# A change to a kernel

A Trainium2 kernel in Tile for eight cores. Each change is traced through the code before it is run; then its result is given, and at the end why.

## The inputs

From the reference program:

~~~python
kernel_name = 'mk_decoder_postln_d1_seqx_r4_b1d858'
~~~

The reference program's inputs, by name, type and shape, before any split over the cores:

~~~text
x: bfloat16 [4, 512, 512]
ctx_1024: bfloat16 [4, 512, 256]
L0_attn_W_in: bfloat16 [512, 2048]
L0_attn_conv_kernel: bfloat16 [1024, 1, 4]
L0_attn_conv_bias: bfloat16 [1024]
L0_attn_W_x: bfloat16 [1024, 160]
L0_attn_W_dt: bfloat16 [128, 1024]
L0_attn_b_dt: bfloat16 [1024]
L0_attn_W_out: bfloat16 [1024, 512]
L0_attn_A_log: bfloat16 [1024, 16]
L0_attn_D: bfloat16 [1024]
L0_xattn_Wq: bfloat16 [128, 256]
L0_xattn_bq: bfloat16 [128]
L0_xattn_Wk: bfloat16 [128, 256]
L0_xattn_bk: bfloat16 [128]
L0_ffn_weight: bfloat16 [512, 512]
L0_ffn_bias: bfloat16 [512]
~~~

## The kernel

This version passes the check below. Lines that stand in the diff are not repeated here, as marked.

~~~python
import numpy as np
from concourse import mybir
import concourse.bass as bass
from concourse.replica_groups import CoreAddress, logical_to_physical_core_id, get_dma_mask_from_physical
A = mybir.AluOpType
F = mybir.ActivationFunctionType
AX = mybir.AxisListType
POOL = mybir.EngineType.Pool
BF = mybir.dt.bfloat16
F32 = mybir.dt.float32
MAGIC = 12582912.0
BIG = 1e30
def input_shard_spec():
# ... lines 14 to 19 stand in the diff
    me = logical_to_physical_core_id(arm.logical, arm.node_id_4)
    to = logical_to_physical_core_id(base + target_rank, arm.node_id_4)
    peer = CoreAddress.from_physical(to)
    return dict(pid=peer.pnc, routing_id=peer.rid), get_dma_mask_from_physical(me, to)
def low(mask, n):
    out = c = 0
    for b in range(16):
        if mask >> b & 1 and c < n:
            out |= 1 << b
            c += 1
    return out
def kernel(tc, ins, outs):
# ... lines 32 to 78 stand in the diff
        SP.dma_start(out=wq[:, 0, :], in_=ins["L0_xattn_Wq"][:, :])
        SP.dma_start(out=wq[:, 1, :], in_=ins["L0_xattn_Wk"][:, :])
        bqk = cp.tile([128, 2], BF, name="bqk")
        SP.dma_start(out=bqk[:, 0:1], in_=ins["L0_xattn_bq"].rearrange("(p o) -> p o", o=1))
        SP.dma_start(out=bqk[:, 1:2], in_=ins["L0_xattn_bk"].rearrange("(p o) -> p o", o=1))
        fw = cp.tile([128, 4, 512], BF, name="fw")
# ... lines 85 to 207 stand in the diff
                wsc = cp.tile([128, 4], F32, name="wsc")
# ... lines 209 to 219 stand in the diff
                    for kd in range(4):
                        T.transpose(tp[:, kd * 128:kd * 128 + 128], wqz[:, a, kd * 128:kd * 128 + 128], idn[:])
# ... lines 222 to 228 stand in the diff
                for c in range(2):
                    tp = ps1("gen", BF, 1024)
                    for a in range(4):
                        T.transpose(tp[:, a * 128:a * 128 + 128], c_sb[:, a, c * 128:c * 128 + 128], idn[:])
                    for w in range(2):
                        T.transpose(tp[:, 512 + w * 128:640 + w * 128], wq[:, w, c * 128:c * 128 + 128], idn[:])
                    S.activation(ctxT[:, c, :], tp[:, 0:512], F.Copy)
                    V.tensor_copy(wqT[:, c, :, :], tp[:, 512:768].rearrange("p (w d) -> p w d", w=2))
                for w in range(2):
                    qp = ps1("gen")
                    for c in range(2):
                        T.matmul(qp[:], wqT[:, c, w, :], ctxT[:, c, :], start=(c == 0), stop=(c == 1))
                    S.activation(qk[:, w, :], qp[:], F.Identity, bias=bqf[:, w:w + 1])
            def attn_prep_b(m):
                ep = ps1("gen")
                T.matmul(ep[:], qk[:, 0, m * 128:m * 128 + 128], qk[:, 1, :], start=True, stop=True)
                nm = wp.tile([128, 1], F32, name="nm")
                V.tensor_reduce(nm[:], ep[:], AX.X, A.max, negate=True)
                pe = wp.tile([128, 512], BF, name="pe")
                sm = wp.tile([128, 1], F32, name="sm")
                S.activation(pe[:], ep[:], F.Exp, bias=nm[:, 0:1], accum_out=sm[:, 0:1])
                rs = wp.tile([128, 1], F32, name="rs")
                V.reciprocal(rs[:], sm[:])
                pn = wp.tile([128, 512], BF, name="pn")
                V.tensor_scalar(pn[:], pe[:], rs[:, 0:1], None, A.mult)
                tp = ps1("gen", BF, 1024)
# ... lines 255 to 370 stand in the diff
~~~

## The check

Each version is built for the chip and then run in the instruction-level simulator with its race detector on. The run must end, and the outputs must be finite and agree with the reference within bounds. A version can fail by a data race, a semaphore race, a deadlock, NaN or inf, wrong values, a read of memory that it has not written, or a refusal by the build. The simulator fills memory that was never written with NaN and refuses most reads of bytes that still belong to an earlier tile. Tile gives a tile its slot at its first write; tiles of one tag take their slots in the order in which the code first writes them, while other ready work may be reordered; a deadlock over slots is found when the kernel is built. The race detector takes semaphore waits and drains, with what follows from them, as order. Queue order serves between TensorE's matmuls and transposes, except in the row-tile case below; on another engine it does not order a compute instruction's write after an earlier compute instruction's read, whatever the distance. It also counts as data races, when nothing orders them, two engines on one PSUM bank and 32-partition quadrant, reads included; two matmuls from different row tiles of one tiling mode into one bank and quadrant; and two Pool instructions in which different Q7 cores both read or both write the same 16 partitions, the cores being counted from each operand's start partition. A wait on an engine's compute instruction covers its earlier compute instructions. Most reads of SBUF or PSUM bytes last written under another tensor's name are refused, padding included.

## Change 1, to the kernel above

~~~diff
--- before.py
+++ after.py
@@ -14,6 +14,14 @@
     return {
         "x": (("core_a", "core_b"), None, None),
         "ctx_1024": (("core_a", "core_b"), None, None),
+        "L0_attn_conv_kernel": ("hbm", None, None),
+        "L0_attn_conv_bias": ("hbm",),
+        "L0_attn_W_x": ("hbm", None),
+        "L0_attn_W_dt": (None, "hbm"),
+        "L0_attn_b_dt": ("hbm",),
+        "L0_attn_W_out": ("hbm", None),
+        "L0_attn_A_log": ("hbm", None),
+        "L0_attn_D": ("hbm",),
     }
 def route(arm, target_rank):
     base = arm.logical - arm.logical % 8
@@ -32,47 +40,41 @@
     nc = tc.nc
     V, S, G, T, SP = nc.vector, nc.scalar, nc.gpsimd, nc.tensor, nc.sync
     x, ctx = ins["x"], ins["ctx_1024"]
-    NJ, NN, H = 8, 16, 128
-    mask_np = np.zeros((8, 128, 1), np.float32)
-    mask_np[1::2] = 1.0
-    mask_d = nc.inline_tensor(mask_np)
+    NJ, NN = 4, 16
+    def pin(i):
+        return tc.keep_in_program_order(i)
     with tc.sbuf_pool(name="cst", bufs=1) as cp, tc.sbuf_pool(name="wrk", bufs=2) as wp, \
             tc.psum_pool(name="ps", bufs=1) as pp, tc.tile_pool(name="dr", bufs=1, space=bass.MemoryType.DRAM) as dp:
         def ps_d1(dt=F32, n=1024):
             return pp.tile([128, n], dt, name="d1", tag="d1", bufs=2)
         def ps1(tag, dt=F32, n=512):
             return pp.tile([128, n], dt, name=tag, tag=tag)
+        x_rows = cp.tile([128, 4, 512], BF, name="x_rows", tag="sxr")
+        w_in = cp.tile([128, 4, 2, 512], BF, name="w_in", tag="swin")
+        X = x[0].rearrange("(a p) h -> p a h", p=128)
+        W = ins["L0_attn_W_in"].rearrange("(k p) (g e) -> p k g e", p=128, g=2)
+        S.dma_start(out=x_rows[:, 0:2, :], in_=X[:, 0:2, :])
         pid = SP.partition_id()
         half = pid % 2
-        x_rows = cp.tile([128, 2, 512], BF, name="x_rows")
-        x_halo = cp.tile([3, 512], BF, name="x_halo")
-        x_res = cp.tile([128, 2, 512], BF, name="x_res")
-        msk = cp.tile([128, 1], F32, name="msk")
-        w_in = cp.tile([128, 4, 2048], BF, name="w_in")
-        SP.dma_start(out=x_rows[:], in_=x[0, bass.ds(half * 256, 256), :].rearrange("(a p) h -> p a h", p=128))
-        SP.dma_start(out=x_halo[:], in_=x[0, bass.ds(half * 253, 3), :])
-        SP.dma_start(out=msk[:], in_=mask_d[bass.ds(pid, 1), :, :].rearrange("o p f -> p (o f)"))
-        W = ins["L0_attn_W_in"].rearrange("(k p) e -> p k e", p=128)
-        S.dma_start(out=w_in[:, 0:2, 0:1024], in_=W[:, 0:2, 0:1024])
-        S.dma_start(out=w_in[:, 2:4, 0:1024], in_=W[:, 2:4, 0:1024])
-        ck = cp.tile([128, 8, 4], BF, name="ck")
-        SP.dma_start(out=ck[:], in_=ins["L0_attn_conv_kernel"].rearrange("(p j) o k -> p j (o k)", j=8))
-        cb = cp.tile([128, 8], BF, name="cb")
-        SP.dma_start(out=cb[:], in_=ins["L0_attn_conv_bias"].rearrange("(p j) -> p j", j=8))
-        w_x = cp.tile([128, 8, 160], BF, name="w_x")
-        SP.dma_start(out=w_x[:], in_=ins["L0_attn_W_x"].rearrange("(p j) d -> p j d", j=8))
-        w_dt = cp.tile([128, 1024], BF, name="w_dt")
+        SP.dma_start(out=w_in[:, :, 0, :], in_=W[:, :, 0, bass.ds(half * 512, 512)])
+        ck = cp.tile([128, 4, 4], BF, name="ck")
+        S.dma_start(out=ck[:], in_=ins["L0_attn_conv_kernel"].rearrange("(p j) o k -> p j (o k)", j=4))
+        cb = cp.tile([128, 4], BF, name="cb")
+        S.dma_start(out=cb[:], in_=ins["L0_attn_conv_bias"].rearrange("(p j) -> p j", j=4))
+        w_x = cp.tile([128, 4, 160], BF, name="w_x")
+        S.dma_start(out=w_x[:], in_=ins["L0_attn_W_x"].rearrange("(p j) d -> p j d", j=4))
+        SP.dma_start(out=x_rows[:, 2:4, :], in_=X[:, 2:4, :])
+        SP.dma_start(out=w_in[:, :, 1, :], in_=W[:, :, 1, bass.ds(half * 512, 512)])
+        w_dt = cp.tile([128, 512], BF, name="w_dt")
         SP.dma_start(out=w_dt[:], in_=ins["L0_attn_W_dt"][:, :])
-        bdt = cp.tile([128, 8], BF, name="bdt")
-        SP.dma_start(out=bdt[:], in_=ins["L0_attn_b_dt"].rearrange("(p j) -> p j", j=8))
-        alog = cp.tile([128, 8, 16], BF, name="alog")
-        SP.dma_start(out=alog[:], in_=ins["L0_attn_A_log"].rearrange("(p j) n -> p j n", j=8))
-        dvec = cp.tile([128, 8], BF, name="dvec")
-        SP.dma_start(out=dvec[:], in_=ins["L0_attn_D"].rearrange("(p j) -> p j", j=8))
-        S.dma_start(out=w_in[:, :, 1024:2048], in_=W[:, :, 1024:2048])
-        w_out = cp.tile([128, 8, 512], BF, name="w_out")
-        SP.dma_start(out=w_out[:], in_=ins["L0_attn_W_out"].rearrange("(p j) h -> p j h", j=8))
-        SP.dma_start(out=x_res[:], in_=x[0, bass.ds(half * 256, 256), :].rearrange("(k a) h -> k a h", a=2))
+        bdt = cp.tile([1, 512], BF, name="bdt")
+        SP.dma_start(out=bdt[:], in_=ins["L0_attn_b_dt"].rearrange("(o e) -> o e", o=1))
+        alog = cp.tile([128, 4, 16], BF, name="alog")
+        SP.dma_start(out=alog[:], in_=ins["L0_attn_A_log"].rearrange("(p j) n -> p j n", j=4))
+        dvec = cp.tile([128, 4], BF, name="dvec")
+        SP.dma_start(out=dvec[:], in_=ins["L0_attn_D"].rearrange("(p j) -> p j", j=4))
+        w_out = cp.tile([128, 4, 512], BF, name="w_out")
+        SP.dma_start(out=w_out[:], in_=ins["L0_attn_W_out"].rearrange("(p j) h -> p j h", j=4))
         c_sb = cp.tile([128, 4, 256], BF, name="c_sb")
         SP.dma_start(out=c_sb[:], in_=ctx[0].rearrange("(a p) c -> p a c", p=128))
         wq = cp.tile([128, 2, 256], BF, name="wq")
@@ -85,123 +87,180 @@
         SP.dma_start(out=fw[:], in_=ins["L0_ffn_weight"].rearrange("(a p) d -> p a d", p=128))
         fb = cp.tile([128, 512], BF, name="fb")
         SP.dma_start(out=fb[:], in_=ins["L0_ffn_bias"][:].partition_broadcast(128))
+        x_res = cp.tile([128, 2, 512], BF, name="x_res")
+        XR = x[0].rearrange("(f k a) h -> k f a h", f=2, a=2)
+        for th in range(2):
+            SP.dma_start(out=x_res[:, th, :], in_=XR[:, th, bass.ds(half, 1), :].rearrange("k o h -> k (o h)"))
         idn = cp.tile([128, 128], BF, name="idn")
         G.memset(idn[:], 0.0)
         G.affine_select(out=idn[:], in_=idn[:], compare_op=A.not_equal, fill=1.0, base=0,
                         pattern=[[-1, 128]], channel_multiplier=1)
-        ones = cp.tile([16, 128], BF, name="ones")
+        ones = cp.tile([1, 256], BF, name="ones")
         V.memset(ones[:], 1.0)
-        zero = cp.tile([128, 16], BF, name="zero")
-        V.memset(zero[:], 0.0)
         gat = [nc.dram_tensor(f"gat{a}", [128, 8, 512], BF) for a in range(2)]
-        sin = [cp.tile([128, 16], BF, name=f"sin{j}") for j in range(NJ)]
-        sout = [cp.tile([128, 16], BF, name=f"sout{j}") for j in range(NJ)]
-        with tc.collective(replica_groups=[list(range(8))], shared_outs=[t[:] for t in sin] + [g_[:] for g_ in gat], sems=NJ + 2) as cc:
-            for arm in tc.SwitchCoreId([POOL], n=128):
-                r = arm.logical % 8
-                if r % 2 == 1:
-                    kw, m = route(arm, r - 1)
-                    for j in range(NJ):
-                        cc.remote_dma(sin[j][:], zero[:], remote_sem=cc.sems[j], dma_engine_mask=low(m, 4), **kw)
+        pdt = [cp.tile([128, 256], BF, name=f"pdt{t}") for t in range(2)]
+        rdt = [cp.tile([128, 256], BF, name=f"rdt{t}") for t in range(2)]
+        pbc = [cp.tile([32, 256], BF, name=f"pbc{t}") for t in range(2)]
+        rbc = [cp.tile([32, 256], BF, name=f"rbc{t}") for t in range(2)]
+        pyo = [cp.tile([128, 512], BF, name=f"pyo{t}") for t in range(2)]
+        ryo = [cp.tile([128, 512], BF, name=f"ryo{t}") for t in range(2)]
+        rcv = [t[:] for t in rdt + rbc + ryo + gat]
+        with tc.collective(replica_groups=[list(range(8))], shared_outs=rcv, sems=6) as cc:
+            xT = cp.tile([128, 4, 512], BF, name="xT", tag="sxT")
+            def x_transposes(th):
+                for kk in range(2):
+                    pt = ps_d1(BF, 2048)
+                    ptv = pt[:, 0:512].rearrange("p (k c) -> p k c", k=2)
+                    for k in range(2):
+                        for a in range(2):
+                            T.transpose(ptv[:, k, a * 128:a * 128 + 128], x_rows[:, th * 2 + a, (kk * 2 + k) * 128:(kk * 2 + k) * 128 + 128], idn[:])
+                    dst = xT[:, kk * 2:kk * 2 + 2, th * 256:th * 256 + 256]
+                    if kk:
+                        V.tensor_copy(dst, ptv)
+                    else:
+                        pin(S.activation(dst, ptv, F.Copy))
+            x_transposes(0)
+            diag = cp.tile([128, 4, 5, 128], BF, name="diag")
             for j in range(NJ):
-                cc.wait_inc(cc.sems[j], 4, acquire=[sin[j][:]])
-            xT = cp.tile([128, 4, 260], BF, name="xT")
-            pt = ps_d1(BF, 2048)
-            ptv = pt[:].rearrange("p (k c) -> p k c", k=4)
-            for k in range(4):
+                for k in range(4):
+                    G.tensor_scalar(diag[:, j, k, :], idn[:], ck[:, j, k:k + 1], None, A.mult)
+            cbf = cp.tile([128, 4], F32, name="cbf")
+            V.tensor_copy(cbf[:], cb[:])
+            hs = cp.tile([128, 4, 2, 2, 128], BF, name="hs")
+            hid = cp.tile([128, 4, 516], BF, name="hid", tag="shid")
+            V.memset(hid[:, :, 0:3], 0.0)
+            Wh = w_in[:, :, 0, :].rearrange("p k (e j) -> p k j e", j=4)
+            Wg = w_in[:, :, 1, :].rearrange("p k (e j) -> p k j e", j=4)
+            def head(th):
+                dt_ps = ps1("gen")
+                bc_ps = ps1("yp")
+                t0 = th * 256
+                op = pp.tile([128, 2, 512], F32, name="op", tag="op")
+                for j in range(NJ):
+                    hp = op[:, j % 2, 0:256]
+                    for k in range(4):
+                        T.matmul(hp, Wh[:, k, j, :], xT[:, k, t0:t0 + 256], start=(k == 0), stop=(k == 3))
+                    V.tensor_copy(hid[:, j, 3 + t0:259 + t0], hp)
+                    vp = ps_d1()
+                    for k in range(4):
+                        T.matmul(vp[:, 0:256], diag[:, j, k, :], hid[:, j, t0 + k:t0 + k + 256], start=(k == 0), stop=(k == 3))
+                    pin(S.activation(hs[:, j, th].rearrange("p a k -> p k a"), vp[:, 0:256].rearrange("p (k a) -> p k a", a=2),
+                                     F.Silu, bias=cbf[:, j:j + 1]))
+                    hsj = hs[:, j, th].rearrange("p a k -> p (a k)")
+                    T.matmul(dt_ps[:, 0:256], w_x[:, j, 0:128], hsj, start=(j == 0), stop=(j == NJ - 1))
+                    T.matmul(bc_ps[0:32, 0:256], w_x[:, j, 128:160], hsj, start=(j == 0), stop=(j == NJ - 1))
+                V.tensor_copy(pbc[th][:], bc_ps[0:32, 0:256])
+                V.tensor_copy(pdt[th][:], dt_ps[:, 0:256])
+                for arm in tc.SwitchCoreId([POOL], n=128):
+                    kw, m = route(arm, (arm.logical % 8) ^ 1)
+                    cc.remote_dma(rbc[th][:], pbc[th][:], remote_sem=cc.sems[th], dma_engine_mask=low(m, 2), **kw)
+                    cc.remote_dma(rdt[th][:], pdt[th][:], remote_sem=cc.sems[th], dma_engine_mask=low(m, 4), **kw)
+                cc.wait_inc(cc.sems[th], 6, acquire=[rdt[th][:], rbc[th][:]])
+            head(0)
+            x_transposes(1)
+            Gt = cp.tile([128, 4, 2, 2, 128], BF, name="Gt")
+            head(1)
+            for j in range(NJ):
+                gp = ps_d1()
+                for k in range(4):
+                    T.matmul(gp[:, 0:512], Wg[:, k, j, :], xT[:, k, :], start=(k == 0), stop=(k == 3))
+                pin(S.activation(Gt[:, j].rearrange("p f a k -> p f k a"),
+                                 gp[:, 0:512].rearrange("p (f k a) -> p f k a", f=2, a=2), F.Silu))
+            for j in range(NJ):
+                G.tensor_scalar(diag[:, j, 4, :], idn[:], dvec[:, j:j + 1], None, A.mult)
+            pin(S.preload_act_table_set("natural_log_exp_and_others"))
+            aneg = cp.tile([128, 4, 16], F32, name="aneg")
+            pin(S.activation(aneg[:], alog[:], F.Exp))
+            V.tensor_scalar(aneg[:], aneg[:], -1.0, None, A.mult)
+            d20 = cp.tile([128, 4, 16], F32, name="d20")
+            a20 = cp.tile([128, 4, 16], F32, name="a20")
+            dcat = [cp.tile([128, 4, 3, 128], F32, name=f"dcat{t}") for t in range(2)]
+            u = [cp.tile([128, 4, 2, 128], BF, name=f"u{t}") for t in range(2)]
+            uT = [cp.tile([128, 4, 128], BF, name=f"uT{t}") for t in range(2)]
+            Be = [cp.tile([128, 16, 128], BF, name=f"Be{t}") for t in range(2)]
+            Cb = [cp.tile([128, 2, 16, 128], BF, name=f"Cb{t}") for t in range(2)]
+            dB = [cp.tile([128, 16, 128], BF, name=f"dB{t}") for t in range(2)]
+            wu = [cp.tile([128, 4, 128], BF, name=f"wu{t}") for t in range(2)]
+            bcs = [cp.tile([32, 256], BF, name=f"bcs{t}") for t in range(2)]
+            bc_d = [dp.tile([3, 16, 128], BF, name=f"bc_d{t}") for t in range(2)]
+            def bc_forms(th):
+                V.tensor_tensor(bcs[th][:], pbc[th][:], rbc[th][:], A.add)
+                SP.dma_start(out=bc_d[th][1:3].rearrange("a n k -> n a k"), in_=bcs[th][16:32, :].rearrange("q (a k) -> q a k", a=2))
+                if th:
+                    SP.dma_start(out=bc_d[th][0], in_=bcs[th][0:16, 0:128])
+                    SP.dma_start(out=Be[th][:].rearrange("p n k -> p (n k)"),
+                                 in_=bc_d[th][0].rearrange("n k -> (n k)").partition_broadcast(128))
+                SP.dma_start(out=Cb[th][:].rearrange("p a n k -> p (a n k)"),
+                             in_=bc_d[th][1:3].rearrange("a n k -> (a n k)").partition_broadcast(128))
+                if not th:
+                    for c in range(2):
+                        bp = ps_d1()
+                        for n in range(8):
+                            T.matmul(bp[:, n * 128:n * 128 + 128], idn[0:32, c * 8 + n:c * 8 + n + 1].to_broadcast([32, 128]),
+                                     bcs[th][:, 0:128], start=True, stop=True)
+                        dst = Be[th][:, c * 8:c * 8 + 8, :].rearrange("p n k -> p (n k)")
+                        if c:
+                            S.activation(dst, bp[:], F.Copy)
+                        else:
+                            V.tensor_copy(dst, bp[:])
+                tp = ps1("yp", BF, 1024)
                 for a in range(2):
-                    T.transpose(ptv[:, k, a * 128:a * 128 + 128], x_rows[:, a, k * 128:k * 128 + 128], idn[:])
-                T.transpose(ptv[:, k, 256:259], x_halo[:, k * 128:k * 128 + 128], idn[0:3, 0:3])
-            V.tensor_scalar(xT[:, :, 0:3], ptv[:, :, 256:259], msk[:, 0:1], None, A.mult)
-            V.tensor_copy(xT[:, 0:2, 3:259], ptv[:, 0:2, 0:256])
-            S.activation(xT[:, 2:4, 3:259], ptv[:, 2:4, 0:256], F.Copy)
-            diag = cp.tile([128, 8, 5, 128], BF, name="diag")
-            for j in range(NJ):
-                for k in range(4):
-                    V.tensor_scalar(diag[:, j, k, :], idn[:], ck[:, j, k:k + 1], None, A.mult)
-                G.tensor_scalar(diag[:, j, 4, :], idn[:], dvec[:, j:j + 1], None, A.mult)
-            cbf = cp.tile([128, 8], F32, name="cbf")
-            V.tensor_copy(cbf[:], cb[:])
-            bdtf = cp.tile([128, 8], F32, name="bdtf")
-            V.tensor_copy(bdtf[:], bdt[:])
-            hs = cp.tile([128, 8, 256], BF, name="hs")
-            hid = cp.tile([128, 8, 260], BF, name="hid", tag="hid")
-            dt_ps = ps1("op0")
-            bc_ps = ps1("op1")
-            Wh = w_in[:, :, 0:1024].rearrange("p k (e j) -> p k j e", j=8)
-            Wg = w_in[:, :, 1024:2048].rearrange("p k (e j) -> p k j e", j=8)
-            for j in range(NJ):
-                hp = ps1("gen" if j % 2 else "yp")
-                for k in range(4):
-                    T.matmul(hp[:, 0:259], Wh[:, k, j, :], xT[:, k, 0:259], start=(k == 0), stop=(k == 3))
-                V.tensor_copy(hid[:, j, 0:259], hp[:, 0:259])
-                vp = ps_d1()
-                for k in range(4):
-                    T.matmul(vp[:, 0:256], diag[:, j, k, :], hid[:, j, k:k + 256], start=(k == 0), stop=(k == 3))
-                S.activation(hs[:, j, :].rearrange("p (a k) -> p k a", a=2), vp[:, 0:256].rearrange("p (k a) -> p k a", a=2),
-                             F.Silu, bias=cbf[:, j:j + 1])
-                T.matmul(dt_ps[:, 0:256], w_x[:, j, 0:128], hs[:, j, :], start=(j == 0), stop=(j == NJ - 1))
-                T.matmul(bc_ps[0:32, 0:256], w_x[:, j, 128:160], hs[:, j, :], start=(j == 0), stop=(j == NJ - 1))
-            dtT = cp.tile([128, 256], BF, name="dtT")
-            V.tensor_copy(dtT[:], dt_ps[:, 0:256])
-            bc = cp.tile([32, 256], BF, name="bc")
-            V.tensor_copy(bc[:], bc_ps[0:32, 0:256])
-            bc_d = dp.tile([2, 2, 16, 128], BF, name="bc_d")
-            for w in range(2):
-                SP.dma_start(out=bc_d[w].rearrange("a n k -> n a k"), in_=bc[w * 16:w * 16 + 16, :].rearrange("q (a k) -> q a k", a=2))
-            Bb = cp.tile([128, 2, 16, 128], BF, name="Bb")
-            Cb = cp.tile([128, 2, 16, 128], BF, name="Cb")
-            c16 = cp.tile([16, 128], BF, name="c16")
-            for w, dst in ((0, Bb), (1, Cb)):
-                SP.dma_start(out=dst[:].rearrange("p a n k -> p (a n k)"),
-                             in_=bc_d[w].rearrange("a n k -> (a n k)").partition_broadcast(128))
-            SP.dma_start(out=c16[:], in_=bc_d[1, 0])
-            Gt = cp.tile([128, 8, 256], BF, name="Gt")
-            for j in range(NJ):
-                gp = ps1("gen" if j % 2 else "yp")
-                for k in range(4):
-                    T.matmul(gp[:, 0:256], Wg[:, k, j, :], xT[:, k, 3:259], start=(k == 0), stop=(k == 3))
-                S.activation(Gt[:, j, :].rearrange("p (a k) -> p k a", a=2), gp[:, 0:256].rearrange("p (k a) -> p k a", a=2), F.Silu)
-            S.preload_act_table_set("natural_log_exp_and_others")
-            aneg = cp.tile([128, 8, 16], F32, name="aneg")
-            S.activation(aneg[:], alog[:], F.Exp)
-            V.tensor_scalar(aneg[:], aneg[:], -1.0, None, A.mult)
-            dcat = cp.tile([128, 8, 3, 128], F32, name="dcat")
-            u = cp.tile([128, 8, 2, 128], BF, name="u")
-            d20 = cp.tile([128, 8, 16], F32, name="d20")
-            a20 = cp.tile([128, 8, 16], F32, name="a20")
-            for g in range(2):
-                js = slice(g * 4, g * 4 + 4)
+                    T.transpose(tp[:, a * 32:a * 32 + 32], bcs[th][:, a * 128:a * 128 + 128], idn[0:32, 0:32])
+                bcT = cp.tile([128, 64], BF, name=f"bcT{th}")
+                V.tensor_copy(bcT[:], tp[:, 0:64])
+                eng = G if th else V
+                eng.tensor_tensor(dB[th][:], idn[:].unsqueeze(1).to_broadcast([128, 16, 128]),
+                                  bcT[:, 32:48].unsqueeze(2).to_broadcast([128, 16, 128]), A.mult)
+                pr = cp.tile([128, 16], F32, name=f"pr{th}")
+                V.tensor_tensor(pr[:], bcT[:, 0:16], bcT[:, 16:32], A.mult)
+                gs = cp.tile([128, 1], F32, name=f"gs{th}")
+                V.tensor_reduce(gs[:], pr[:], AX.X, A.add)
+                gT = cp.tile([128, 128], BF, name=f"gT{th}")
+                V.tensor_scalar(gT[:], idn[:], gs[:, 0:1], None, A.mult)
+                return gT
+            onb = cp.tile([128, 128], BF, name="onb")
+            V.memset(onb[:], 1.0)
+            def softplus(th, j0, j1):
+                n = (j1 - j0) * 256
+                js = slice(j0, j1)
                 dps = ps_d1()
-                for jj in range(4):
-                    j = g * 4 + jj
-                    T.matmul(dps[:, jj * 256:jj * 256 + 256], w_dt[:].rearrange("p (e j) -> p j e", j=8)[:, j, :], dtT[:],
-                             start=True, stop=True)
-                mt = wp.tile([128, 4, 256], F32, name="mt", tag="E")
-                for jj in range(4):
-                    V.tensor_scalar(mt[:, jj, :], dps[:, jj * 256:jj * 256 + 256], bdtf[:, g * 4 + jj:g * 4 + jj + 1], 40.0, A.add, A.min)
-                S.activation(mt[:], mt[:], F.Exp)
-                S.activation(mt[:], mt[:], F.Ln, bias=1.0)
-                for jj in range(4):
-                    j = g * 4 + jj
-                    V.scalar_tensor_tensor(dcat[:, j, 0:2, :].rearrange("p a k -> p (a k)"), dps[:, jj * 256:jj * 256 + 256],
-                                           bdtf[:, j:j + 1], mt[:, jj, :], A.add, A.max)
-                V.tensor_tensor(u[:, js].rearrange("p j a k -> p j (a k)"), dcat[:, js, 0:2, :].rearrange("p j a k -> p j (a k)"),
-                                hs[:, js, :], A.mult)
-                V.tensor_tensor(dcat[:, js, 2, :], dcat[:, js, 0, :], dcat[:, js, 1, :], A.add)
-                V.tensor_tensor(d20[:, js, :], aneg[:, js, :], dcat[:, js, 2, 0:1].to_broadcast([128, 4, 16]), A.mult)
-                V.memset(dcat[:, js, 2, 0:1], BIG)
-                S.activation(a20[:, js, :], d20[:, js, :], F.Exp)
-            cbp = cp.tile([16, 128], BF, name="cbp")
-            V.tensor_tensor(cbp[:], c16[:], bc[0:16, 0:128], A.mult)
-            g_ps = ps1("gen")
-            T.matmul(g_ps[:, 0:128], ones[:], cbp[:], start=True, stop=True)
-            gb = cp.tile([128, 128], BF, name="gb")
-            V.tensor_copy(gb[:], g_ps[:, 0:128])
-            wu = cp.tile([128, 8, 128], BF, name="wu")
-            V.tensor_tensor(wu[:], u[:, :, 0, :], gb[:].unsqueeze(1).to_broadcast([128, 8, 128]), A.mult)
-            wT = cp.tile([128, 4, 512], BF, name="wT")
-            atT = cp.tile([128, 4, 512], BF, name="atT")
+                for jj in range(j0, j1):
+                    o = dps[:, (jj - j0) * 256:(jj - j0) * 256 + 256]
+                    wj = w_dt[:].rearrange("p (e j) -> p j e", j=4)[:, jj, :]
+                    T.matmul(o, bdt[:].rearrange("o (e j) -> o j e", j=4)[:, jj, :], ones[:], start=True, stop=False)
+                    T.matmul(o, wj, pdt[th][:], start=False, stop=False)
+                    T.matmul(o, wj, rdt[th][:], start=False, stop=True)
+                mt = wp.tile([128, 1024], F32, name="mt", bufs=1)
+                V.tensor_scalar(mt[:, 0:n], dps[:, 0:n], 40.0, None, A.min)
+                pin(S.activation(mt[:, 0:n], mt[:, 0:n], F.Exp))
+                pin(S.activation(mt[:, 0:n], mt[:, 0:n], F.Ln, bias=1.0))
+                dc = dcat[th]
+                V.tensor_tensor(dc[:, js, 0:2, :].rearrange("p j a k -> p j (a k)"), dps[:, 0:n].rearrange("p (j c) -> p j c", c=256),
+                                mt[:, 0:n].rearrange("p (j c) -> p j c", c=256), A.max)
+                V.tensor_tensor(dc[:, js, 2, :], dc[:, js, 0, :], dc[:, js, 1, :], A.add)
+                V.tensor_tensor(u[th][:, js].rearrange("p j a k -> p j (a k)"), dc[:, js, 0:2, :].rearrange("p j a k -> p j (a k)"),
+                                hs[:, js, th].rearrange("p j a k -> p j (a k)"), A.mult)
+                if th:
+                    V.tensor_tensor(d20[:, js, :], aneg[:, js, :], dc[:, js, 2, 0:1].to_broadcast([128, j1 - j0, 16]), A.mult)
+                V.memset(dc[:, js, 2, 0:1], BIG)
+                if th:
+                    S.activation(a20[:, js, :], d20[:, js, :], F.Exp)
+                tp = ps1("gen", BF, 1024)
+                for jj in range(j0, j1):
+                    T.transpose(tp[:, jj * 128:jj * 128 + 128], u[th][:, jj, 1, :], idn[:])
+                V.tensor_copy(uT[th][:, js, :], tp[:, j0 * 128:j1 * 128].rearrange("p (j e) -> p j e", e=128))
+            def wu_make(th, gT):
+                g_ps = ps1("gen")
+                T.matmul(g_ps[:, 0:128], onb[:], gT[:], start=True, stop=True)
+                gb = cp.tile([128, 128], BF, name=f"gb{th}")
+                V.tensor_copy(gb[:], g_ps[:, 0:128])
+                V.tensor_tensor(wu[th][:], u[th][:, :, 0, :], gb[:].unsqueeze(1).to_broadcast([128, 4, 128]), A.mult)
+            softplus(0, 0, 1)
+            g0 = bc_forms(0)
+            softplus(0, 1, 4)
+            wu_make(0, g0)
+            wT = cp.tile([128, 4, 512], BF, name="wT", tag="sxr")
+            atT = cp.tile([128, 4, 512], BF, name="atT", tag="sxT")
             def ffn_prep():
                 wmx = cp.tile([128, 4], F32, name="wmx")
                 V.tensor_reduce(wmx[:], fw[:], AX.X, A.max, apply_absolute_value=True)
@@ -209,11 +268,11 @@
                 winv = cp.tile([128, 4], F32, name="winv")
                 V.tensor_scalar(wsc[:], wmx[:], 1e-8, 1.0 / 127.0, A.max, A.mult)
                 V.reciprocal(winv[:], wsc[:])
-                wqz = cp.tile([128, 4, 512], BF, name="wqz", tag="hid")
+                wqz = cp.tile([128, 4, 512], BF, name="wqz", tag="swin")
                 mag = cp.tile([128, 1], F32, name="mag")
                 V.memset(mag[:], MAGIC)
                 for a in range(4):
-                    wf = wp.tile([128, 512], F32, name="wf", bufs=1)
+                    wf = wp.tile([128, 512], F32, name="wf", tag="fC", bufs=1)
                     G.tensor_scalar(wf[:], fw[:, a, :], winv[:, a:a + 1], mag[:, 0:1], A.mult, A.add)
                     G.tensor_scalar(wqz[:, a, :], wf[:], -MAGIC, wsc[:, a:a + 1], A.add, A.mult)
                     tp = ps1("gen", BF, 1024)
@@ -222,7 +281,7 @@
                     S.activation(wT[:, :, a * 128:a * 128 + 128], tp[:, 0:512].rearrange("p (k o) -> p k o", k=4), F.Copy)
             ctxT = cp.tile([128, 2, 512], BF, name="ctxT")
             wqT = cp.tile([128, 2, 2, 128], BF, name="wqT")
-            qk = cp.tile([128, 2, 512], F32, name="qk")
+            qk = cp.tile([128, 2, 512], F32, name="qk", tag="shid")
             def attn_prep_a():
                 bqf = cp.tile([128, 2], F32, name="bqf")
                 V.tensor_copy(bqf[:], bqk[:])
@@ -255,116 +314,140 @@
                 for a in range(4):
                     T.transpose(tp[:, a * 128:a * 128 + 128], pn[:, a * 128:a * 128 + 128], idn[:])
                 S.activation(atT[:, :, m * 128:m * 128 + 128], tp[:, 0:512].rearrange("p (a m) -> p a m", a=4), F.Copy)
-            op_ps = [ps1("op0"), ps1("op1")]
-            for a in range(2):
-                T.matmul(op_ps[a][:], idn[:], x_res[:, a, :], start=True, stop=False)
-            for j in range(NJ):
-                E = wp.tile([128, 3, 16, 128], BF, name="E")
-                b = wp.tile([128, 2, 16, 128], BF, name="b")
-                eng = V if j == 0 else G
-                for a in range(2):
-                    eng.tensor_tensor(b[:, a], Bb[:, a], u[:, j, a, :].unsqueeze(1).to_broadcast([128, 16, 128]), A.mult)
-                t1 = wp.tile([128, 16, 128], BF, name="t1")
-                so = wp.tile([128, 16, 128], BF, name="so")
-                tmp0 = wp.tile([128, 16], F32, name="tmp0")
-                V.tensor_tensor(tmp0[:], a20[:, j, :], sin[j][:], A.mult)
-                for h in range(2):
-                    ns = slice(h * 8, h * 8 + 8)
-                    for n in range(h * 8, h * 8 + 8):
-                        S.activation(E[:, :, n, :], dcat[:, j], F.Exp, scale=aneg[:, j, n:n + 1])
-                    V.tensor_tensor(t1[:, ns], E[:, 1, ns], b[:, 0, ns], A.mult)
-                    d1 = ps_d1()
-                    for q in range(2):
-                        cs = slice(h * 8 + q * 4, h * 8 + q * 4 + 4)
-                        T.matmul(d1[:, q * 512:q * 512 + 512], idn[:], b[:, 1, cs], start=True, stop=False)
-                        T.matmul(d1[:, q * 512:q * 512 + 512], idn[:], t1[:, cs], start=False, stop=True)
-                    d1v = d1[:].rearrange("p (n k) -> p n k", k=128)
-                    V.tensor_tensor(d1v[:, :, 0], d1v[:, :, 0], tmp0[:, ns], A.add)
-                    V.tensor_tensor_scan(so[:, ns].rearrange("p n k -> p (n k)"), E[:, 2, ns].rearrange("p n k -> p (n k)"),
-                                         d1[:], 0.0, A.mult, A.add)
-                V.tensor_copy(sout[j][:], so[:, :, 127])
-                for arm in tc.SwitchCoreId([POOL], n=128):
-                    r = arm.logical % 8
-                    if r % 2 == 0:
-                        kw, m = route(arm, r + 1)
-                        cc.remote_dma(sin[j][:], sout[j][:], remote_sem=cc.sems[j], dma_engine_mask=low(m, 4), **kw)
-                q_ = wp.tile([128, 16, 2, 128], BF, name="q_", bufs=1)
-                p_ = wp.tile([128, 16, 128], BF, name="p_", bufs=1)
-                V.tensor_tensor(q_[:, :, 1, :], so[:], Cb[:, 1], A.mult)
-                V.tensor_tensor(p_[:, :, 1:128], E[:, 0, :, 1:128], so[:, :, 0:127], A.mult)
-                V.tensor_tensor(p_[:, :, 0], E[:, 0, :, 0], sin[j][:], A.mult)
-                V.tensor_tensor(q_[:, :, 0, :], p_[:], Cb[:, 0], A.mult)
-                y_ps = ps1("yp")
-                T.matmul(y_ps[:, 0:256], diag[:, j, 4, :], hs[:, j, :], start=True, stop=False)
-                T.matmul(y_ps[:, 0:128], idn[:], wu[:, j, :], start=False, stop=False)
-                for n in range(NN):
-                    T.matmul(y_ps[:, 0:256], idn[:], q_[:, n].rearrange("p a k -> p (a k)"), start=False, stop=(n == NN - 1))
-                yz = wp.tile([128, 256], BF, name="yz")
-                V.tensor_tensor(yz[:], y_ps[:, 0:256], Gt[:, j, :], A.mult)
-                for a in range(2):
-                    T.matmul(op_ps[a][:], yz[:, a * 128:a * 128 + 128], w_out[:, j, :], start=False, stop=(j == NJ - 1))
-                if j == 1:
-                    attn_prep_a()
-                if 2 <= j < 6:
-                    attn_prep_b(j - 2)
-                if j == 6:
-                    ffn_prep()
             def layernorm(dst, src, nm):
                 st = wp.tile([128, 6], F32, name=nm + "st")
                 V.bn_stats(st[:], src)
                 mv = wp.tile([128, 2], F32, name=nm + "mv")
                 V.bn_aggr(mv[:], st[:])
                 rstd = wp.tile([128, 1], F32, name=nm + "rs")
-                S.activation(rstd[:], mv[:, 1:2], F.Ln, bias=eps[:, 0:1])
-                S.activation(rstd[:], rstd[:], F.Exp, scale=-0.5)
+                G.tensor_scalar(rstd[:], mv[:, 1:2], 1e-5, -0.5, A.add, A.pow)
                 V.tensor_scalar(dst, src, mv[:, 0:1], rstd[:, 0:1], A.subtract, A.mult)
-            eps = cp.tile([128, 1], F32, name="eps")
-            V.memset(eps[:], 1e-5)
-            for a in range(2):
-                x1 = wp.tile([128, 512], BF, name="x1")
-                layernorm(x1[:], op_ps[a][:], "l1")
-                tp = ps_d1(BF, 2048)
+            hA = S.partition_id() % 2
+            hV = V.partition_id() % 2
+            def tail(th, op):
+                S.activation(pyo[th][:], op[:, bass.ds(1 - hA, 1), :].rearrange("p o h -> p (o h)"), F.Copy)
+                for arm in tc.SwitchCoreId([POOL], n=128):
+                    kw, m = route(arm, (arm.logical % 8) ^ 1)
+                    cc.remote_dma(ryo[th][:], pyo[th][:], remote_sem=cc.sems[2 + th], dma_engine_mask=low(m, 4), **kw)
+                cc.wait_inc(cc.sems[2 + th], 4, acquire=[ryo[th][:]])
+                z = wp.tile([128, 512], F32, name="z", tag="fA", bufs=1)
+                V.tensor_tensor(z[:], op[:, bass.ds(hV, 1), :].rearrange("p o h -> p (o h)"), x_res[:, th, :], A.add)
+                z2 = wp.tile([128, 512], F32, name="z2", tag="fB", bufs=1)
+                V.tensor_tensor(z2[:], z[:], ryo[th][:], A.add)
+                x1 = wp.tile([128, 512], BF, name="x1", tag="bA", bufs=1)
+                layernorm(x1[:], z2[:], "l1")
+                tp = ps1("gen", BF, 1024)
                 for k in range(4):
                     T.transpose(tp[:, k * 128:k * 128 + 128], x1[:, k * 128:k * 128 + 128], idn[:])
-                x1T = wp.tile([128, 512], BF, name="x1T")
-                V.tensor_copy(x1T[:], tp[:, 0:512])
-                r2 = ps_d1()
-                T.matmul(r2[:, 0:512], idn[:], x1[:], start=True, stop=False)
-                for k in range(4):
-                    T.matmul(r2[:, 0:512], x1T[:, k * 128:k * 128 + 128], atT[:, k, :], start=False, stop=(k == 3))
-                x2 = wp.tile([128, 512], F32, name="x2", tag="t1")
-                layernorm(x2[:], r2[:, 0:512], "l2")
+                x1T = wp.tile([128, 512], BF, name="x1T", tag="bB", bufs=1)
+                S.activation(x1T[:], tp[:, 0:512], F.Copy)
+                r2 = ps1("gen")
+                T.matmul(r2[:], idn[:], x1[:], start=True, stop=False)
+                for k in range(4):
+                    T.matmul(r2[:], x1T[:, k * 128:k * 128 + 128], atT[:, k, :], start=False, stop=(k == 3))
+                x2 = wp.tile([128, 512], F32, name="x2", tag="fA", bufs=1)
+                layernorm(x2[:], r2[:], "l2")
                 xm = wp.tile([128, 1], F32, name="xm")
                 V.tensor_reduce(xm[:], x2[:], AX.X, A.max, apply_absolute_value=True)
                 xs = wp.tile([128, 1], F32, name="xs")
                 V.tensor_scalar(xs[:], xm[:], 1.0 / 127.0, 1e-12, A.mult, A.max)
                 xi = wp.tile([128, 1], F32, name="xi")
                 V.reciprocal(xi[:], xs[:])
-                xf = wp.tile([128, 512], F32, name="xf", tag="E")
+                xf = wp.tile([128, 512], F32, name="xf", tag="fB", bufs=1)
                 V.tensor_scalar(xf[:], x2[:], xi[:, 0:1], MAGIC, A.mult, A.add)
-                xq = wp.tile([128, 512], BF, name="xq")
+                xq = wp.tile([128, 512], BF, name="xq", tag="bA", bufs=1)
                 V.tensor_scalar(xq[:], xf[:], MAGIC, None, A.subtract)
-                xb = wp.tile([128, 512], F32, name="xb", tag="so")
+                xb = wp.tile([128, 512], F32, name="xb", tag="fC", bufs=1)
                 G.tensor_tensor(xb[:], x2[:], fb[:], A.add)
-                tp = ps_d1(BF, 2048)
+                tp = ps1("gen", BF, 1024)
                 for k in range(4):
                     T.transpose(tp[:, k * 128:k * 128 + 128], xq[:, k * 128:k * 128 + 128], idn[:])
-                xqT = wp.tile([128, 512], BF, name="xqT")
-                V.tensor_copy(xqT[:], tp[:, 0:512])
-                y3 = ps1("gen" if a else "yp")
+                xqT = wp.tile([128, 512], BF, name="xqT", tag="bB", bufs=1)
+                S.activation(xqT[:], tp[:, 0:512], F.Copy)
+                y3 = ps1("gen")
                 for k in range(4):
                     T.matmul(y3[:], xqT[:, k * 128:k * 128 + 128], wT[:, k, :], start=(k == 0), stop=(k == 3))
-                r3 = wp.tile([128, 512], F32, name="r3", tag="b")
+                r3 = wp.tile([128, 512], F32, name="r3", tag="fA", bufs=1)
                 V.scalar_tensor_tensor(r3[:], y3[:], xs[:, 0:1], xb[:], A.mult, A.add)
-                o3 = wp.tile([128, 512], BF, name="o3")
+                o3 = wp.tile([128, 512], BF, name="o3", tag="bC", bufs=1)
                 layernorm(o3[:], r3[:], "l3")
-                ov = outs[0].rearrange("b (f k a) h -> a k (b f) h", f=2, a=2)
+                ov = outs[0].rearrange("b (f k a) h -> f k b a h", f=2, a=2)
                 for arm in tc.SwitchCoreId([POOL, mybir.EngineType.SP], n=128):
                     r = arm.logical % 8
                     kw, m = route(arm, 0)
                     if r:
-                        cc.remote_dma(gat[a][:, r, :], o3[:], remote_sem=cc.sems[NJ + a], dma_engine_mask=low(m, 4), **kw)
+                        cc.remote_dma(gat[th][:, r, :], o3[:], remote_sem=cc.sems[4 + th], dma_engine_mask=low(m, 4), **kw)
                     else:
-                        cc.wait_inc(cc.sems[NJ + a], 28, acquire=[gat[a][:]])
-                        SP.dma_start(out=ov[a, :, 0, :], in_=o3[:])
-                        SP.dma_start(out=ov[a, :, 1:8, :], in_=gat[a][:, 1:8, :])
+                        cc.wait_inc(cc.sems[4 + th], 28, acquire=[gat[th][:]])
+                        SP.dma_start(out=ov[th, :, 0, 0, :], in_=o3[:])
+                        SP.dma_start(out=ov[th, :, 0, 1, :], in_=gat[th][:, 1, :])
+                        SP.dma_start(out=ov[th, :, 1:4, :, :].rearrange("k b a h -> k b (a h)"),
+                                     in_=gat[th][:, 2:8, :].rearrange("k (b a) h -> k b (a h)", a=2))
+            carry = [cp.tile([128, 16], BF, name=f"carry{j}") for j in range(NJ)]
+            for it in range(8):
+                th, j = it // 4, it % 4
+                if j == 0:
+                    op = pp.tile([128, 2, 512], F32, name="op", tag="op")
+                if it == 1:
+                    g1 = bc_forms(1)
+                    softplus(1, 0, 4)
+                    wu_make(1, g1)
+                E = wp.tile([128, 3, 16, 128], BF, name="E")
+                b = wp.tile([128, 16, 128], BF, name="b")
+                ue = u[th][:, j, 0, :].unsqueeze(1).to_broadcast([128, 16, 128])
+                if it == 0:
+                    V.tensor_tensor(b[:], Be[th][:], ue, A.mult)
+                else:
+                    G.tensor_tensor(b[:], Be[th][:], ue, A.mult)
+                t1 = wp.tile([128, 16, 128], BF, name="t1")
+                so = wp.tile([128, 16, 128], BF, name="so")
+                if th:
+                    tmp0 = wp.tile([128, 16], BF, name="tmp0")
+                    V.tensor_tensor(tmp0[:], a20[:, j, :], carry[j][:], A.mult)
+                for h in range(2):
+                    ns = slice(h * 8, h * 8 + 8)
+                    for n in range(h * 8, h * 8 + 8):
+                        S.activation(E[:, :, n, :], dcat[th][:, j], F.Exp, scale=aneg[:, j, n:n + 1])
+                    V.tensor_tensor(t1[:, ns], E[:, 1, ns], b[:, ns], A.mult)
+                    d1 = ps_d1()
+                    d1v = d1[:].rearrange("p (n k) -> p n k", k=128)
+                    for q in range(2):
+                        cs = slice(h * 8 + q * 4, h * 8 + q * 4 + 4)
+                        o = d1[:, q * 512:q * 512 + 512]
+                        T.matmul(o, uT[th][:, j, :], dB[th][:, cs], start=True, stop=False)
+                        if th:
+                            T.matmul(d1v[:, q * 4:q * 4 + 4, 0], idn[:], tmp0[:, cs], start=False, stop=False)
+                        T.matmul(o, idn[:], t1[:, cs], start=False, stop=True)
+                    V.tensor_tensor_scan(so[:, ns].rearrange("p n k -> p (n k)"), E[:, 2, ns].rearrange("p n k -> p (n k)"),
+                                         d1[:], 0.0, A.mult, A.add)
+                q_ = wp.tile([128, 16, 2, 128], BF, name="q_")
+                p_ = wp.tile([128, 16, 128], BF, name="p_", bufs=1)
+                G.tensor_tensor(q_[:, :, 1, :], so[:], Cb[th][:, 1], A.mult)
+                V.tensor_tensor(p_[:, :, 1:128], E[:, 0, :, 1:128], so[:, :, 0:127], A.mult)
+                if th:
+                    V.tensor_tensor(p_[:, :, 0], E[:, 0, :, 0], carry[j][:], A.mult)
+                else:
+                    V.memset(p_[:, :, 0], 0.0)
+                    V.tensor_copy(carry[j][:], so[:, :, 127])
+                V.tensor_tensor(q_[:, :, 0, :], p_[:], Cb[th][:, 0], A.mult)
+                y_ps = ps1("yp")
+                hsj = hs[:, j, th].rearrange("p a k -> p (a k)")
+                T.matmul(y_ps[:, 0:256], diag[:, j, 4, :], hsj, start=True, stop=False)
+                T.matmul(y_ps[:, 0:128], idn[:], wu[th][:, j, :], start=False, stop=False)
+                for n in range(NN):
+                    T.matmul(y_ps[:, 0:256], idn[:], q_[:, n].rearrange("p a k -> p (a k)"), start=False, stop=(n == NN - 1))
+                yz = wp.tile([128, 256], BF, name="yz")
+                V.tensor_tensor(yz[:], y_ps[:, 0:256], Gt[:, j, th].rearrange("p a k -> p (a k)"), A.mult)
+                for a in range(2):
+                    T.matmul(op[:, a, :], yz[:, a * 128:a * 128 + 128], w_out[:, j, :], start=(j == 0), stop=(j == NJ - 1))
+                if it == 1:
+                    attn_prep_a()
+                    attn_prep_b(0)
+                if it == 2:
+                    attn_prep_b(1)
+                    attn_prep_b(2)
+                    ffn_prep()
+                if it == 3:
+                    attn_prep_b(3)
+                if j == 3:
+                    tail(th, op)
~~~

### Trace

1. Hunks in order.
   - Shard spec: eight attention weights are now split over "hbm".
   - Loads: x_rows holds all 512 tokens, w_in half the channels, NJ 8→4, `pin` is added, and several tags share slots (sxr, swin, sxT, shid).
   - Collective: sems drop to 6; pdt/rdt, pbc/rbc, pyo/ryo replace sin/sout.
   - Front end: `x_transposes`, `head`, gates, `bc_forms`, `softplus`, `wu_make`.
   - Tags of wqz, wf and qk change. Layernorm's rstd moves to G with pow. `tail` is a function. The scan loop has 8 trips, (th, j), with `carry`.

2. Shapes of the shards. W_in stays whole and is viewed "(k p) (g e)" with `bass.ds(half * 512, 512)`; with 2048 columns, g=0/1 are hidden and gate, and each core takes 512 of 1024. Conv, W_x, A_log, D and W_out arrive as 512 rows and split "(p j)" with j=4; W_dt as [128, 512]. Local channel is e*4+j everywhere, matching `Wh` "(e j)". That half equals the hbm index rests on the unprinted loader; the old code already used pid%2 as the position in the pair.

3. PSUM. d1: 4 KiB × 2 slots = 4 banks. op: 4 KiB = 2. gen and yp: 1 each. Total 8 of 8, so it fits.

4. SBUF is near the limit, so in bytes, padded to 32.
   - Loads through x_res 30208; idn and ones 768; exchange tiles 8192; xT 4096; diag 5120; cbf 32; hs 4096; hid 4128; Gt 4096. Running 60736.
   - aneg/d20/a20 768; dcat 12288; u, uT 6144; Be 8192; Cb 16384; dB 8192; wu 2048; bcs, bcT, pr, gs, gT, onb, gb 2752; small ffn 128; ctxT, wqT, bqf 3104; carry 128. cst is 120864.
   - wrk: mt 4096; fA/fB/fC 6144; pe, pn 4096; small 960; bA/bB/bC 3072; E 24576; b, t1, so 24576; tmp0 64; q_ 16384; p_ 4096; yz 1024. That is 89088.
   - Sum 209952 against about 208 KiB, the usable size the Trainium skill gives on its SBUF page. About 3 KiB remain.

5. Shared slots. x_rows is last read in `x_transposes(1)`; wT is first written in ffn_prep at it=2. xT is last read by the gate matmuls; atT first written at it=1. w_in likewise before wqz, hid before qk. Every byte later read of wT (a=0..3), atT (m=0..3) and qk is rewritten. atT's m=3 comes at it=3 in `attn_prep_b(3)`, just before `tail(0, op)`. No cycle.

6. Conv edges. `V.memset(hid[:, :, 0:3], 0.0)`; head(0) fills 3..258, head(1) 259..514. The head(1) tap k=3 reads 259..514, and tap 0 reads 256..511, whose first three were written by head(0). Column 515 is never read.

7. Exchange counts. Each core sends rbc on 2 engines and rdt on 4, and `cc.wait_inc(cc.sems[th], 6, ...)` needs all six, so neither transfer alone meets it. sems 2,3 take 4 each; sems 4,5 take 7×4 = 28. Each semaphore is waited on once. Sends precede waits on every core, and receive buffers are separate per th, so a fast peer cannot overwrite data still in use.

8. Could two groups in one bank break? In `softplus`, o is 256 columns, so jj=0 and jj=1 share a bank and both begin with `start=True`. The skill's PSUM page says a start clears the bits of the whole bank over the written quadrants. In written order jj=0's three matmuls end before jj=1's start, so its finished data stays. If the scheduler lifted jj=1's bias matmul (ready early) above jj=0's `rdt` matmul, jj=0 would be overwritten. Tile's bank tracking gives two TensorE instructions in one bank of a tensor queue order, which is read here as program order. It also covers K=1 beside K=128: both start at row 0 and are of different tiling modes.

9. Other starts. bp: eight matmuls, nothing accumulates across them. d1: one group per bank; `T.matmul(d1v[:, q * 4:q * 4 + 4, 0], idn[:], tmp0[:, cs], start=False...)` lands on four columns whose bits the first matmul set, so it adds. y_ps: the group covers 0:256, and the 0:128 middle matmul adds.

10. Scan algebra, j=0. dB[k',n,k] = idn·bcT[k',32+n], thus uT·dB = u1[k]·B1[n,k]. t1 = E1·B0·u0. E2 at k=0 is exp(aneg·1e30) = 0, which resets each n. In th=1, d20 is taken before `V.memset(dc[:, js, 2, 0:1], BIG)`, and a20·carry enters column 0. For the even output, p_ column 0 is 0 in th=0 and E0·carry in th=1; wu supplies C0·B0·u0 through gT's row broadcast. carry[j] is written at trips 0..3 and read at 4..7. Be[0] by one-hot columns of idn gives row n of bcs; Be[1] comes through bc_d[1][0], written only `if th`. bc_d[0][0] is neither written nor read.

11. PSUM order. yp: head, head, bc_forms(0), y_ps 0, bc_forms(1), y_ps 1; y_ps 0 needs only it=0 work. gen inside tail: tp, r2, tp, y3, each consumed before the next. op: two heads, then th=0, th=1; th=1 waits for tail(0)'s two reads.

12. Register-indexed reads. S takes `bass.ds(1 - hA, 1)`, V takes `bass.ds(hV, 1)`: different banks at run time, since hA = hV. Each is within 0..1. V's add has one PSUM input. Cross-core: core with half h keeps tokens th*256+2k+h, and x_res holds XR[:, th, half]. The partner's pyo is its op[1−its half], the same rows. These match.

13. Tail buffers of one slot. fA: z is consumed by z2, x2 by xf and xb before r3, which needs xb. fB: z2 before xf. bA: x1 is read by transposes and the r2 matmul before xq. All ordered by data.

14. Output. gat row r = 2b+a; `ov[th, :, 1:4, :, :]` merges a and h, adjacent rows 2k, 2k+1, so contiguous. r=0 and r=1 go separately. All 512 rows of four batches are covered.

15. Legality. `G.tensor_scalar(rstd[:], mv[:, 1:2], 1e-5, -0.5, A.add, A.pow)` touches SBUF only; the Trainium skill does not say whether Pool takes pow. No G operand is in PSUM. The pinned ScalarE order matches data order.

16. Weighing. No certain fault appears. The open points are the 3 KiB margin, pow on Pool, and the bank order in `softplus`. The riskiest new access is the second start in dps's bank; it closes through the same-bank queue order, with the groups written one after another. The forecast is that the version passes.

Verdict before the run: it passes the check (chance of passing: 77 in 100).

### Result

The version was refused by the build.

~~~text
AssertionError: tensor_scalar on nc.gpsimd: op0=add and op1=pow must each be one of bypass, add, subtract, mult, max, min, is_equal, is_gt, is_ge, is_le, is_lt, the Pool engine's TENSOR_SCALAR op set (neuron-cc: NCC_IXCG966 "Instruction engine check failed (Pool)"; a bit-vector op pair is a Vector-engine-only form there, NCC_IBIR766). not_equal and the bit-vector ops run on nc.vector.tensor_scalar; divide, pow, mod and abs_max on neither engine's tensor_scalar
~~~

## Trying a fix

The build refuses `G.tensor_scalar(rstd[:], mv[:, 1:2], 1e-5, -0.5, A.add, A.pow)`: op0=add is in the listed Pool set, op1=pow is not, and the message adds that pow runs on neither engine's `tensor_scalar`. Step 15 left this op open. The line came with the change, which dropped two activations and the `eps` tile. It stands once, in `layernorm`, which `tail` calls three times for each `th`. A repair has to supply (variance + 1e-5) to the power -0.5 without pow in `tensor_scalar`. Moving the line to V would be refused too. ScalarE can form it as Exp(-0.5 * Ln(variance + eps)), and both functions are in the already preloaded `natural_log_exp_and_others`. The bias gets its [128, 1] tile back, filled before the first call. No other printed line uses pow.

~~~diff
--- before.py
+++ after.py
@@ -315,4 +315,6 @@
                     T.transpose(tp[:, a * 128:a * 128 + 128], pn[:, a * 128:a * 128 + 128], idn[:])
                 S.activation(atT[:, :, m * 128:m * 128 + 128], tp[:, 0:512].rearrange("p (a m) -> p a m", a=4), F.Copy)
+            eps = cp.tile([128, 1], F32, name="eps")
+            V.memset(eps[:], 1e-5)
             def layernorm(dst, src, nm):
                 st = wp.tile([128, 6], F32, name=nm + "st")
@@ -321,5 +323,6 @@
                 V.bn_aggr(mv[:], st[:])
                 rstd = wp.tile([128, 1], F32, name=nm + "rs")
-                G.tensor_scalar(rstd[:], mv[:, 1:2], 1e-5, -0.5, A.add, A.pow)
+                S.activation(rstd[:], mv[:, 1:2], F.Ln, bias=eps[:, 0:1])
+                S.activation(rstd[:], rstd[:], F.Exp, scale=-0.5)
                 V.tensor_scalar(dst, src, mv[:, 0:1], rstd[:, 0:1], A.subtract, A.mult)
             hA = S.partition_id() % 2
~~~

The two activations and their bias tile are the form that the passing kernel used, so the refused op is gone and the values keep the same formula. `eps` adds 32 bytes per partition against the roughly 3 KiB that step 4 leaves. ScalarE gains six pairs of small instructions, all tied to their data. The remaining risk is a fault that the early refusal hid: the register-indexed PSUM reads, the reuse of `o3`'s single slot behind its sends, or the tight SBUF total. Chance of passing: 66 in 100.

The patched version passed the check.

The run confirms that the build accepts the version without pow and that the outputs agree with the reference in the simulator; the patched version was not run on a chip. The patch cures the fault. It gives up one part of the change, the move of `rstd` to Pool, so the Ln and Exp pair is on ScalarE again. The two hunks were run only together.

## Why change 1 failed

The deciding rule comes from the message; none of the skill pages is needed for it: an engine's `tensor_scalar` takes only the ops of its own set, and the build asserts this for both ops, here for op1 of the `rstd` line in `layernorm`. Before the change, `rstd` was formed by two ScalarE activations, so no `tensor_scalar` carried a power.

On a chip. The build refuses this version, so no program exists and nothing reaches a chip.

The trace in hindsight. Step 15 is the step that failed. It quoted the deciding line, checked that its operands lie in SBUF, left open whether Pool takes pow, and went on; step 16 named the point as open, yet forecast a pass at 77. Legality of the op on its engine was assumed.

The printed code gave a warning: the diff deletes the Ln and Exp pair and the `eps` tile for a single Pool instruction, and `A.pow` occurs nowhere else in the printed code. The other `G.tensor_scalar` calls use only mult and add. That is a hint, not the rule, which had to be known.

Step 8 read same-bank queue order between TensorE instructions as program order: Tile gives two TensorE accesses to one bank of one tile no wait, only queue order. That reading was not the fault here: the patched version keeps those `softplus` lines and passed. Step 4's sum adds up to the stated 209952, and space was not what the message reported.

To carry over. When a change moves arithmetic onto `nc.gpsimd.tensor_scalar`, check op0 and op1 each against the Pool set in the message; pow is accepted by tensor_scalar on neither Pool nor the Vector engine.
